# A change to a kernel

A Trainium2 kernel in raw Bass. Each change is traced through the code before it is run; then its result is given, and at the end why.

## The inputs

From the reference program:

~~~python
kernel_name = 'mk_adaln_ffn_d1_seqx_r4_0e0580'
~~~

The reference program's inputs, by name, type and shape:

~~~text
x: float32 [128, 64, 512]
cond_1024: float32 [128, 256]
L0_cond_W3: float32 [256, 512]
L0_cond_b3: float32 [512]
L0_cond_W2: float32 [512, 512]
L0_cond_b2: float32 [512]
L0_ffn_gate_w: float32 [64, 512]
L0_ffn_w_gate: float32 [64, 512, 352]
L0_ffn_w_up: float32 [64, 512, 352]
L0_ffn_w_down: float32 [64, 352, 512]
L0_ffn_sw_gate: float32 [512, 704]
L0_ffn_sw_up: float32 [512, 704]
L0_ffn_sw_down: float32 [704, 512]
~~~

## The kernel

This version passes the check below. Parts that the changes do not touch are left out, as marked.

~~~python
import concourse.bass as bass
from concourse import mybir
from contextlib import ExitStack
F32 = mybir.dt.float32
F32R = mybir.dt.float32r
I32 = mybir.dt.int32
ALU = mybir.AluOpType
ACT = mybir.ActivationFunctionType
AX = mybir.AxisListType.X
P = 128
TOPK = 6
CAP = 64
SQ = 32
EXP_UNDERFLOW = -87.3365447
TAKEN = 5.0
SENTINEL = 1.0
def adaln_moe_ffn_kernel(nc, x, cond, W3, b3, W2, b2, gate_w, w_gate, w_up, w_down,
                         sw_gate, sw_up, sw_down, out):
    B, N, D = x.shape
    T = B * N
    Q = cond.shape[1]
    E, _, I = w_gate.shape
    IS = sw_gate.shape[1]
    CH = 512
    NCH = T // CH
    J = CH // P
    KC = D // P
    QC = Q // P
    BPT = P // N
    BPC = CH // N
    NT = IS // P
    TAIL = IS - NT * P
    KT = NT + 1
    GT = 2 * NT + 1
    ROW = D + E
    IT = -(-I // P)
    ITAIL = I - (IT - 1) * P
    NP = E // 2
    NR = CAP // 8
    ND = NCH // 2
    PPC = NP // ND
    GU_SHARE, FIRST_EXPERTS, EXPERTS_APART = 12 / 17, 2.0, 2.7
# ... lines 43 to 45 left out
    table = nc.dram_tensor("table", [T + CAP, ROW], F32, kind="Internal").ap()
    hT = nc.dram_tensor("hT", [ND, P, KC * CH], F32, kind="Internal").ap()
    def chunk_of(v):
        return 2 * v + 1 if v < ND else 2 * (v - ND)
    ctx = ExitStack()
    with ctx:
        arena_bytes = 207 * 1024 + 512
        ctx.enter_context(nc.sbuf_tensor("arena", [P, arena_bytes // 4], F32))
        base = nc.sbuf_base - arena_bytes
        class Place:
            def __init__(self, at):
                self.at = at
            def __call__(self, name, shape, dt=F32):
                n = 4
                for s in shape[1:]:
                    n *= s
                t = nc.alloc_sbuf_tensor_at(name, shape, dt, offset=self.at)
                self.at += -(-n // 32) * 32
                assert self.at <= base + arena_bytes, (name, self.at - base)
                return t
        def sem(name):
            return ctx.enter_context(nc.semaphore(name))
# ... lines 68 to 98 left out
        ez = keep("ez", [P, J, E])
# ... lines 100 to 107 left out
        cand = keep("cand", [P, CAP + CH])
        route_end = keep.at
        lg = keep("lg", [P, J, E])
# ... lines 111 to 116 left out
        ssum = keep("ssum", [P, J])
# ... lines 118 to 147 left out
        w2s = st("w2s", [P, KC, D])
        xmh1 = st("xmh1", [P, KC, CH], F32R)
        xml1 = st("xml1", [P, KC, CH], F32R)
        assert st.at <= a_end
        gu_in = Place(gu_at)("gu_in", [P, GT, 2, KC, P])
# ... lines 153 to 157 left out
        gws = cs("gws", [E, KC, P])
        zrows = hrow[0:CAP, :, :].rearrange("p b c -> p (b c)")
        bank = [ctx.enter_context(nc.psum_tensor(f"bank{i}", [P, 512], F32)) for i in range(8)]
        class Sems:
# ... lines 162 to 181 left out
            xml_ready = sem("xml_ready")
            cond_filled = sem("cond_filled")
            cond_taken = sem("cond_taken")
            hT_stored = sem("hT_stored")
            h_loaded = sem("h_loaded")
            hh_ready = sem("hh_ready")
            hl_ready = sem("hl_ready")
            rows_taken = sem("rows_taken")
            rows_stored = sem("rows_stored")
            lraw_filled = sem("lraw_filled")
            lraw_taken = sem("lraw_taken")
            logits_filled = sem("logits_filled")
            route_step = sem("route_step")
            z_ready = sem("z_ready")
            exp_ready = sem("exp_ready")
            ranks_ready = sem("ranks_ready")
            scores_ready = sem("scores_ready")
            ranksT_filled = sem("ranksT_filled")
            merge_step = sem("merge_step")
            final_step = sem("final_step")
            gu_filled = sem("gu_filled")
            silu_ready = sem("silu_ready")
            prod_ready = sem("prod_ready")
            ah_ready = sem("ah_ready")
            al_ready = sem("al_ready")
            down_filled = sem("down_filled")
            down_taken = sem("down_taken")
            rank_step = sem("rank_step")
            slots_filled = sem("slots_filled")
            slots_ready = sem("slots_ready")
            rowsT_filled = sem("rowsT_filled")
# ... lines 213 to 235 left out
        def wait(eng, semaphore, value):
            if value > 0:
                eng.wait_ge(semaphore, value)
        def rows_of(w, q):
            return w[q * P:(q + 1) * P, :].rearrange("(k j) i -> j k i", j=SQ)
# ... lines 241 to 265 left out
        SPLITS = splits_before[len(pieces)]
        assert (GT + J) % 3 == 0
        def xm_tile(t, j):
            return t[:, :, j * P:(j + 1) * P]
        def xm_place(n, j):
            return (prod if (n == 0 or n % 2 == 1) and j >= 2 else xm)[:, j % 2, :]
        def split_x(n):
            return (xmh1, xml1) if n == 1 else (xmh, xml)
        def x_bank(n, j):
            return bank[((3, 4, 0, 1), (2, 3, 4, 0))[n][j] if n < 2 else 3 + j % 2]
        def x_free(n, j):
            if n == 0:
                return 6 + 2 * j if j < 2 else 8 + 2 * (j - 1)
            return 3 * (J * n + j - j % 2) + 4 + 2 * (j % 2)
        def cond_bank(n, oc):
            return bank[(5, 6, 1, 5)[oc] if n == 0 else 5 + oc % 2]
        def lraw_bank(n):
            return bank[7 if n == 0 else 5]
        def logits_bank(n):
            return bank[7] if n == 0 else bank[3] if n % 2 == 0 else bank[6]
        def second_stage():
            done, p, turned = 0.0, 0, 0
            for v in range(ND, 2 * ND):
                for n in range(GT + J):
# ... lines 290 to 293 left out
                    if p <= NP and done >= FIRST_EXPERTS + p * EXPERTS_APART:
                        yield "experts", p, 0
                        p += 1
                    elif turned < p and turned < NP and done >= FIRST_EXPERTS + (turned + 0.5) * EXPERTS_APART:
                        yield "turn", turned, 0
                        turned += 1
            assert p == NP + 1 and turned == NP
        sums, after_scatter, after_add = 0, {}, {}
        for kind, n, j in second_stage():
            if kind == "experts" and n > 0:
                sums += 2
                after_scatter[n - 1] = sums
            if kind == "down" and n < 2 * ND - 1 and j % 2 == 1:
                sums += 1
                after_add[n, j // 2] = sums
        SUMS = sums
        def down_place(v, j):
            return outst2[:, j % 2, :] if v >= ND and j >= 2 else outst[:, j % 2, :]
        MERGE_STEPS = 1 + 2 * NR
        ROUTE_STEPS = 6
        LAST = NCH - 1
        block = ctx.enter_context(nc.Block())
        @block.sync
        def _(sp):
            def load_x(n):
                if n >= 2:
                    sp.wait_ge(s.xt_filled, J * (n - 1))
                if n == 0:
                    for j in range(J):
                        sp.dma_start(x32[:, 0, j, :], xf[j * P:(j + 1) * P, :]).then_inc(x_begun[j], 16)
                else:
                    sp.dma_start(x32[:, n % 2, :, :], xf[n * CH:(n + 1) * CH, :].rearrange(
                        "(j p) d -> p j d", p=P)).then_inc(x_loaded[n % 2], 16)
            def keep_x(n):
                sp.dma_start(of[n * CH:(n + 1) * CH, :].rearrange("(p r) d -> p (r d)", p=P),
                             xf[n * CH:(n + 1) * CH, :].rearrange("(p r) d -> p (r d)", p=P)).then_inc(s.x_kept, 16)
            def store_hT(u):
                sp.wait_ge(s.cond_taken, KC * (2 * u + 1))
                sp.dma_start(hT[u], h32[:, :, :].rearrange("p k t -> p (k t)")).then_inc(s.hT_stored, 16)
            def load_hT(u):
                sp.wait_ge(s.hT_stored, 16 * (u + 1))
                if u == 0:
                    sp.wait_ge(s.rows_taken, KC * NCH)
                sp.wait_ge(s.hh_ready, KC * (NCH + u))
                sp.wait_ge(s.hl_ready, KC * (NCH + u))
                sp.dma_start(h32[:, :, :].rearrange("p k t -> p (k t)"), hT[u]).then_inc(s.h_loaded, 16)
            def store_rows(n):
                sp.wait_ge(s.rows_taken, KC * (n + 1))
                for a in range(4):
                    sp.dma_start(table[n * CH:(n + 1) * CH, a * P:(a + 1) * P].rearrange("(b i) c -> i b c", i=SQ),
                                 hrow[a * SQ:(a + 1) * SQ, :, :]).then_inc(s.rows_stored, 16)
            def store_scores(n):
                sp.wait_ge(s.scores_ready, n + 1)
                sp.dma_start(table[n * CH:(n + 1) * CH, D:ROW].rearrange("(j p) r -> p j r", p=P),
                             sc[:, n % 2, :, :]).then_inc(scores_stored[n % 2], 16)
            def load_xr(v, j):
                wait(sp, out_stored[j % 2], 16 * (2 * v + j // 2))
                if v == 0 and j < 2:
                    sp.wait_ge(s.piece_split_l, splits_before[1])
                    sp.wait_ge(s.cond_filled, 2 * KC)
                at = chunk_of(v) * CH + j * P
                sp.dma_start(outst[:, j % 2, :], xf[at:at + P, :]).then_inc(xr_loaded[j % 2], 16)
            def store_out(v, j):
                sp.wait_ge(s.down_taken, J * v + j + 1)
                at = chunk_of(v) * CH + j * P
                sp.dma_start(of[at:at + P, :], outst[:, j % 2, :]).then_inc(out_stored[j % 2], 16)
            gv = w_gate.rearrange("e (p kc) n -> e p (kc n)", kc=KC)
            uv = w_up.rearrange("e (p kc) n -> e p (kc n)", kc=KC)
            def load_gate(p):
                wait(sp, s.egate_filled, p - 1)
                for e in range(2):
                    sp.dma_start(wg[p % 2][e][:, :], gv[p + NP * e]).then_inc(gate_in[p % 2][e], 16)
            def load_up(p):
                wait(sp, s.eup_filled, p - 1)
                for e in range(2):
                    sp.dma_start(wu[p % 2][e][:, :], uv[p + NP * e]).then_inc(up_in[p % 2][e], 16)
            def load_down(p):
                wait(sp, s.edown_filled, p)
                for e in range(2):
                    src = w_down[p + NP * e]
                    sp.dma_start(wd[e][:, 0:IT - 1, :],
                                 src[0:(IT - 1) * P, :].rearrange("(i p) d -> p i d", p=P)).then_inc(down_in[e], 16)
                    sp.dma_start(wd[e][0:ITAIL, IT - 1, :], src[(IT - 1) * P:I, :]).then_inc(down_in[e], 16)
# ... lines 377 to 384 left out
            def load_piece(n):
                for src, dst in pieces[n][0]:
                    sp.dma_start(dst, src).then_inc(piece_loaded[n], 16)
# ... lines 388 to 394 left out
            sp.wait_ge(s.zero_rows, 1)
            sp.dma_start(table[T:T + CAP, :], zrows[:, 0:ROW]).then_inc(s.pads_stored, 16)
            sp.dma_start(of[T:T + CAP, :], zrows[:, 0:D]).then_inc(s.pads_stored, 16)
            for n in range(3, len(pieces) - 2):
                load_piece(n)
# ... lines 400 to 404 left out
            def body(i):
                a, b, c, d = 2 * i, 2 * i + 1, 2 * i + 2, 2 * i + 3
                if i > 0:
                    if c < NCH:
                        load_x(c)
                    store_out(i - 1, 2)
                    load_xr(i - 1, 3)
                if i == 0:
                    load_x(d)
                    load_xr(i, 0)
                    load_xr(i, 1)
                    keep_x(0)
                    store_scores(a)
                    store_rows(b)
                else:
                    store_scores(a)
                    store_rows(b)
                    store_out(i - 1, 3)
                    if c < NCH:
                        load_x(d)
                    load_xr(i, 0)
                    load_xr(i, 1)
                store_scores(b)
                if c < NCH:
                    store_hT(c // 2)
                    store_out(i, 0)
                    load_xr(i, 2)
                    store_rows(c)
                    store_out(i, 1)
                    keep_x(c)
# ... lines 435 to 440 left out
            load_up(0)
            sp.wait_ge(s.logits_filled, NCH)
            load_gate(1)
            load_up(1)
# ... lines 445 to 477 left out
        def _(pool):
# ... lines 479 to 486 left out
            def gather(p):
                wait(pool, s.y_ready, p - 2)
                nc.gpsimd.indirect_dma_start(
                    out=hg[p % 3][:, :], out_offset=None, in_=table,
                    in_offset=bass.IndirectOffsetOnAxis(ap=idx_pair[:, p:p + 1], axis=0)).then_inc(gathered[p % 3], 16)
            def scatter(p):
                pool.wait_ge(s.y_ready, p + 1)
                for e, idx in ((0, idx_pair[0:CAP, p:p + 1]), (1, idx_hi[:, p:p + 1])):
                    wait(pool, s.added, 16 * (after_scatter[p] - 2 + e))
                    nc.gpsimd.indirect_dma_start(
                        out=of, out_offset=bass.IndirectOffsetOnAxis(ap=idx, axis=0),
                        in_=ysc[p % 3][e * CAP:(e + 1) * CAP, :], in_offset=None,
                        compute_op=ALU.add).then_inc(s.added, 16)
            def add_out(v, half):
                pool.wait_ge(s.down_taken, J * v + 2 * half + 2)
                pool.wait_ge(s.added, 16 * (after_add[v, half] - 1))
                at = chunk_of(v) * CH + 2 * half * P
                nc.gpsimd.dma_start(of[at:at + 2 * P, :].rearrange("(j p) d -> p j d", p=P),
                                    (outst2 if half else outst)[:, :, :],
                                    accum_op=ALU.add).then_inc(s.added, 16)
# ... lines 507 to 527 left out
        def _(act):
            def copy(o, i):
                return nc.scalar.activation(o, i, ACT.Copy)
            def split_xm(n, j):
                if j == 0:
                    wait(act, s.cond_filled, KC * n if n > 1 else 0)
                act.wait_ge(s.xm_ready, J * n + j + 1)
                copy(xm_tile(split_x(n)[0], j), xm_place(n, j).rearrange("p (k t) -> p k t", k=KC)).then_inc(s.xmh_ready, 1)
            def take_cond(n, oc):
                act.wait_ge(s.cond_filled, KC * n + oc + 1)
                wait(act, s.rows_taken, KC * (n - 1) + oc + 1)
                wait(act, s.hl_ready, KC * (n - 1) + oc + 1)
                if oc == 0:
                    wait(act, s.lraw_filled, n)
                    wait(act, s.gu_filled, GT * (n // 2))
                    wait(act, s.hT_stored, 16 * ((n + 1) // 2))
                nc.scalar.activation(h32[:, oc, :], cond_bank(n, oc)[:, :], ACT.Relu,
                                     bias=b2c[:, oc:oc + 1]).then_inc(s.cond_taken, 1)
                act.wait_ge(s.cond_taken, KC * n + oc + 1)
                copy(hh[:, oc, :], h32[:, oc, :]).then_inc(s.hh_ready, 1)
            def take_lraw(n):
                act.wait_ge(s.lraw_filled, n + 1)
                wait(act, s.logits_filled, n)
                copy(lsb[:, :], lraw_bank(n)[:, :]).then_inc(s.lraw_taken, 1)
            def exp_scores(n):
                act.wait_ge(s.z_ready, n + 1)
                wait(act, s.scores_ready, n)
                nc.scalar.activation(ez[:, :, :], z[:, :, :], ACT.Exp).then_inc(s.exp_ready, 1)
            def silu(v, i):
                t = min(2 * i, GT - 1)
                act.wait_ge(s.gu_filled, GT * v + t + 1)
                wait(act, s.al_ready, KT * v + i - 1)
                m = TAIL if i == NT else P
                nc.scalar.activation(prod[0:m, i % 2, :], bank[t % 3][0:m, :], ACT.Silu).then_inc(s.silu_ready, 1)
            def split_a(v, i):
                if i == 0:
                    wait(act, s.down_filled, J * v)
                    if v == 0:
                        act.wait_ge(s.piece_split_l, splits_before[1])
                act.wait_ge(s.prod_ready, KT * v + i + 1)
                m = TAIL if i == NT else P
                copy(ah[0:m, i, :], prod[0:m, i % 2, :]).then_inc(s.ah_ready, 1)
            def split_piece(n, parts=None):
                act.wait_ge(piece_loaded[n], 16 * len(pieces[n][0]))
                for h_part, _, src in pieces[n][1][parts or slice(None)]:
                    copy(h_part, src).then_inc(s.piece_split_h, 1)
            act.wait_ge(s.condT_filled, 1)
            copy(condT[:, :, :], bank[5][:, 0:QC * B].rearrange("p (k b) -> p k b", k=QC)).then_inc(s.condT_ready, 1)
            act.wait_ge(s.bias_loaded, 16 * (1 + P // SQ))
            act.wait_ge(s.q_filled, 1)
            for fc in range(KC):
                op = nc.scalar.activation(qT[:, fc, :], bank[6][:, fc * B:(fc + 1) * B], ACT.Relu,
# ... lines 580 to 585 left out
            split_xm(0, 3)
            act.wait_ge(s.gateT_filled, 1)
            copy(gw2[:, :, 0:E], bank[7][:, 0:KC * E].rearrange("p (k e) -> p k e", k=KC)).then_inc(s.gw2_ready, 1)
            take_cond(0, 0)
            take_cond(0, 1)
# ... lines 591 to 595 left out
            take_cond(0, 3)
            split_piece(1)
            split_piece(2)
            take_lraw(0)
            def body(i):
                a, b, c, d = 2 * i, 2 * i + 1, 2 * i + 2, 2 * i + 3
                v, more = i, 2 * i + 2 < NCH
                for oc in range(KC):
                    take_cond(b, oc)
                    if i == 0:
                        split_piece(3 + oc)
                    elif oc == 0:
                        exp_scores(a)
                take_lraw(b)
                if more:
                    split_xm(c, 0)
                silu(v, 0)
                if more:
                    split_xm(c, 1)
                split_a(v, 0)
                if i == 0:
                    exp_scores(a)
                silu(v, 1)
                if 0 < i < ND - 1:
                    split_xm(c, 2)
                elif i > 0:
                    exp_scores(b)
                split_a(v, 1)
                if 0 < i < ND - 1:
                    split_xm(c, 3)
                silu(v, 2)
                if i == 0:
                    split_xm(c, 2)
                    split_xm(c, 3)
                split_a(v, 2)
                silu(v, 3)
                if i == 0:
                    split_piece(7)
                split_a(v, 3)
                if i == 0:
                    split_piece(8)
                silu(v, 4)
                split_a(v, 4)
                silu(v, 5)
                split_a(v, 5)
                if more:
                    exp_scores(b)
                    take_cond(c, 0)
                    take_cond(c, 1)
                    take_cond(c, 2)
                    take_cond(c, 3)
                    split_xm(d, 0)
                    split_xm(d, 1)
                    split_xm(d, 2)
                    split_xm(d, 3)
                    take_lraw(c)
            for i in range(ND):
                body(i)
            def split_h(u):
                act.wait_ge(s.h_loaded, 16 * (u + 1))
                act.wait_ge(s.gu_filled, GT * (ND + u))
                for k in range(KC):
                    copy(hh[:, k, :], h32[:, k, :]).then_inc(s.hh_ready, 1)
            def take_rowsT(p):
                if p < NP:
                    act.wait_ge(s.rowsT_filled, p + 1)
                    copy(hgt[:, :, :], bank[5][:, :].rearrange("p (k t) -> p k t", k=KC)).then_inc(s.rowsT_ready, 1)
            def silu_expert(p):
                act.wait_ge(s.egate_filled, p + 1)
                wait(act, s.eact_ready, p)
                nc.scalar.activation(esilu[:, :], bank[3][:, 0:I], ACT.Silu).then_inc(s.esilu_ready, 1)
            split_h(0)
            for kind, n, j in second_stage():
                if kind == "gate_up":
                    if j % 2 == 0:
                        silu(n, j // 2)
                    if j % 2 == 1 or j == GT - 1:
                        split_a(n, j // 2)
                    if j == GT - 1 and n + 1 < 2 * ND:
# ... lines 675 to 682 left out
        def _(dve):
            def lower(o, full, high):
                return nc.vector.tensor_tensor(o, full, high.bitcast(F32), ALU.subtract)
            def xt(n, j):
                return x_bank(n, j)[:, :].rearrange("p (k b t) -> p k b t", k=KC, b=BPT)
            def sum_xt(n, j, at):
                dve.wait_ge(s.xt_filled, J * n + j + 1)
                nc.vector.reduce_sum(vsum[:, at, :, :], xt(n, j), AX).then_inc(s.vsum_step, 1)
            def scale_xt(n, j, at):
                def xm4(q):
                    return xm_place(n, j + q).rearrange("p (k b t) -> p k b t", k=KC, b=BPT)
                def of_batches(t, q):
                    first_batch = n * BPC + (j + q) * BPT
                    return t[:, :, first_batch:first_batch + BPT]
                def spread(t):
                    return t.unsqueeze(3).to_broadcast([P, KC, BPT, N])
# ... lines 699 to 717 left out
            def take_xt(n, j):
                dve.wait_ge(s.xm_ready, J * n + j)
                for q in range(2):
                    sum_xt(n, j + q, q)
                scale_xt(n, j, 0)
            def split_xm(n, j):
                dve.wait_ge(s.xmh_ready, J * n + j + 1)
                high, low = split_x(n)
                lower(xm_tile(low, j), xm_place(n, j).rearrange("p (k t) -> p k t", k=KC),
                      xm_tile(high, j)).then_inc(s.xml_ready, 1)
            def take_rows(n, oc):
                dve.wait_ge(s.cond_taken, KC * n + oc + 1)
                if oc == 0:
                    wait(dve, s.rows_stored, 64 * n)
                nc.vector.transpose(hrow[:, :, oc * SQ:(oc + 1) * SQ],
                                    h32[:, oc, :].rearrange("p (b i) -> p b i", i=SQ)).then_inc(s.rows_taken, 1)
            def split_piece(n, parts=slice(None)):
                for k in range(*parts.indices(len(pieces[n][1]))):
                    h_part, l_part, src = pieces[n][1][k]
                    dve.wait_ge(s.piece_split_h, splits_before[n] + k + 1)
                    lower(l_part, src, h_part).then_inc(s.piece_split_l, 1)
            def split_h(n, oc):
                dve.wait_ge(s.hh_ready, KC * n + oc + 1)
                lower(hl[:, oc, :], h32[:, oc, :], hh[:, oc, :]).then_inc(s.hl_ready, 1)
            def product(v, i):
                t = min(2 * i + 1, GT - 1)
                dve.wait_ge(s.gu_filled, GT * v + t + 1)
                dve.wait_ge(s.silu_ready, KT * v + i + 1)
                m, up0 = (TAIL, TAIL) if i == NT else (P, 0)
                nc.vector.tensor_tensor(prod[0:m, i % 2, :], bank[t % 3][up0:up0 + m, :], prod[0:m, i % 2, :],
                                        ALU.mult).then_inc(s.prod_ready, 1)
            def split_a(v, i):
                dve.wait_ge(s.ah_ready, KT * v + i + 1)
                if i < NT:
                    lower(al[:, i, :], prod[:, i % 2, :], ah[:, i, :]).then_inc(s.al_ready, 1)
                else:
                    lower(ah[TAIL:P, NT, :], prod[0:TAIL, i % 2, :], ah[0:TAIL, NT, :]).then_inc(s.al_ready, 1)
            def take_down(v, j):
                dve.wait_ge(s.down_filled, J * v + j + 1)
                if v < ND or v == 2 * ND - 1:
                    if v < ND:
                        dve.wait_ge(xr_loaded[j % 2], 16 * (2 * v + j // 2 + 1))
                    else:
                        dve.wait_ge(last_loaded[j], 16)
                    nc.vector.tensor_tensor(down_place(v, j), bank[(GT + j) % 3][:, :], down_place(v, j),
                                            ALU.add).then_inc(s.down_taken, 1)
                else:
                    if v > ND:
                        dve.wait_ge(s.added, 16 * after_add[v - 1, j // 2])
                    elif j < 2:
                        dve.wait_ge(out_stored[j % 2], 32 * ND)
                    nc.vector.tensor_copy(down_place(v, j), bank[(GT + j) % 3][:, :]).then_inc(s.down_taken, 1)
            step = [0]
            def link(op):
                step[0] += 1
                op.then_inc(s.route_step, 1)
                dve.wait_ge(s.route_step, step[0])
            def route(n):
                parts = logits_bank(n)[:, :].rearrange("p (j h e) -> p h j e", j=J, h=2)
                dve.wait_ge(s.logits_filled, n + 1)
                link(nc.vector.tensor_copy(lg[:, :, :], parts[:, 1, :, :]))
                link(nc.vector.tensor_tensor(lg[:, :, :], parts[:, 0, :, :], lg[:, :, :], ALU.add))
                for j in range(J):
                    op = nc.vector.max(top[:, j, :], lg[:, j, :])
                link(op)
                nc.vector.tensor_tensor(pick[:, :, 0:TOPK], top[:, :, 0:TOPK],
                                        top[:, :, 0:1].to_broadcast([P, J, TOPK]), ALU.subtract)
                wait(dve, s.exp_ready, n)
                link(nc.vector.tensor_tensor(z[:, :, :], lg[:, :, :], top[:, :, 0:1].to_broadcast([P, J, E]), ALU.subtract))
                nc.vector.tensor_scalar(zx[:, :, 0:E], z[:, :, :], EXP_UNDERFLOW, None, ALU.max).then_inc(s.z_ready, 1)
                link(nc.vector.tensor_scalar(pick[:, :, 0:TOPK], pick[:, :, 0:TOPK], EXP_UNDERFLOW, None, ALU.max))
                for j in range(J):
                    op = nc.vector.match_replace(marked[:, j, :], pick[:, j, :], zx[:, j, :], TAKEN)
                link(op)
                wait(dve, s.ranksT_filled, n // 2)
                for j in range(J):
                    at = n * J + j
                    op = nc.vector.tensor_scalar(ranks[:, n % 2, j, :], marked[:, j, 0:E], TAKEN - 1.0,
                                                 tokrank[:, at:at + 1], ALU.is_ge, ALU.mult)
                op.then_inc(s.ranks_ready, 1)
            def score(n):
                dve.wait_ge(s.exp_ready, n + 1)
                link(nc.vector.reduce_sum(ssum[:, :], ez[:, :, :], AX))
                link(nc.vector.reciprocal(rsum[:, :], ssum[:, :]))
                wait(dve, scores_stored[n % 2], 16 * (n // 2))
                nc.vector.tensor_tensor(sc[:, n % 2, :, :], ez[:, :, :],
                                        rsum[:, :].unsqueeze(2).to_broadcast([P, J, E]),
                                        ALU.mult).then_inc(s.scores_ready, 1)
            def take_ranksT(i):
                dve.wait_ge(s.ranksT_filled, i + 1)
                wait(dve, s.merge_step, MERGE_STEPS * i)
                nc.vector.tensor_copy(cand[:, CAP:CAP + CH], bank[7][:, :]).then_inc(s.merge_step, 1)
            def merge(i, r):
                eight = first[:, 8 * r:8 * r + 8]
                dve.wait_ge(s.merge_step, MERGE_STEPS * i + 1 + 2 * r)
                nc.vector.max(eight, cand[:, :]).then_inc(s.merge_step, 1)
                dve.wait_ge(s.merge_step, MERGE_STEPS * i + 2 + 2 * r)
                if r < NR - 1:
                    nc.vector.match_replace(cand[:, :], eight, cand[:, :], 0.0).then_inc(s.merge_step, 1)
                else:
                    nc.vector.tensor_copy(cand[:, 0:CAP], first[:, :]).then_inc(s.merge_step, 1)
            def merges(i, rounds):
                for r in rounds:
                    merge(i, r)
            def body(i):
                a, b, c, d = 2 * i, 2 * i + 1, 2 * i + 2, 2 * i + 3
                v, more = i, 2 * i + 2 < NCH
                if i > 0:
                    route(a)
# ... lines 827 to 839 left out
                if i in (1, 2):
                    merges(i - 1, (2, 3, 4) if i == 1 else (5, 6, 7))
                if not more:
                    last_half(i)
                    return
# ... lines 845 to 875 left out
                else:
                    route(b)
                    split_xm(c, 0)
                    product(v, 0)
                    split_xm(c, 1)
                    split_a(v, 0)
                    take_xt(c, 2)
                    product(v, 1)
                    split_xm(c, 2)
                    split_a(v, 1)
                    split_xm(c, 3)
                    product(v, 2)
                    if i == 1:
                        merges(0, (5, 6))
                    else:
                        take_ranksT(i)
                    split_a(v, 2)
                    if i == 1:
                        merge(0, 7)
                        take_ranksT(i)
                    else:
                        merge(i, 0)
                        merge(i, 1)
                    product(v, 3)
                    if i > 1:
                        merge(i, 2)
                    split_a(v, 3)
                    merge(i, 3 if i > 1 else 0)
                    product(v, 4)
                    merge(i, 4 if i > 1 else 1)
                    split_a(v, 4)
                    product(v, 5)
# ... lines 908 to 910 left out
                    split_h(c, 0)
                    split_h(c, 1)
                    take_xt(d, 2)
                    split_h(c, 2)
                    split_h(c, 3)
                for j in range(J):
                    split_xm(d, j)
                take_down(v, 0)
                for oc in range(KC):
                    take_rows(c, oc)
                take_down(v, 1)
                if i == 0:
                    take_ranksT(i)
                    merges(i, (0, 1))
                else:
                    merges(i, (2, 3) if i == 1 else (5, 6))
                take_down(v, 2)
                if i > 0:
                    merge(i, 4 if i == 1 else 7)
            def last_half(i):
                b, v = 2 * i + 1, i
                route(b)
                product(v, 0)
                split_a(v, 0)
                score(b)
                take_ranksT(i)
                product(v, 1)
                merge(i, 0)
                split_a(v, 1)
                merge(i, 1)
                merge(i, 2)
                product(v, 2)
                merge(i, 3)
                split_a(v, 2)
                merge(i, 4)
                merge(i, 5)
                product(v, 3)
                merge(i, 6)
# ... lines 949 to 963 left out
            def combine():
                done = [0]
                def then(op):
                    done[0] += 1
                    op.then_inc(s.final_step, 1)
                    dve.wait_ge(s.final_step, done[0])
                dve.wait_ge(s.merge_step, MERGE_STEPS * ND)
                nc.vector.tensor_copy(both[:, 0:CAP], first[0:E, :])
                then(nc.vector.tensor_copy(both[:, CAP:2 * CAP], first[E:P, :]))
                for r in range(NR):
                    eight = final[:, 8 * r:8 * r + 8]
                    then(nc.vector.max(eight, both[:, :]))
                    if r < NR - 1:
                        then(nc.vector.match_replace(both[:, :], eight, both[:, :], 0.0))
            def slot_ranks():
                done = [0]
                def then(op):
                    done[0] += 1
                    op.then_inc(s.rank_step, 1)
                    dve.wait_ge(s.rank_step, done[0])
                for half in range(2):
                    op = nc.vector.tensor_copy(firstp[:, half * CAP:(half + 1) * CAP], final[half * NP:(half + 1) * NP, :])
                then(op)
                then(nc.vector.scalar_tensor_tensor(out=slotp[:, :], in0=firstp[:, :], scalar=0.0, in1=slot_no[:, :],
                                                    op0=ALU.is_equal, op1=ALU.mult))
                nc.vector.tensor_tensor(slotp[:, :], slotp[:, :], firstp[:, :], ALU.subtract).then_inc(s.rank_step, 1)
            def slot_rows():
                dve.wait_ge(s.slots_filled, 1)
                nc.vector.tensor_scalar(idx_pair[:, :], bank[5][:, 0:NP], float(T), None, ALU.add)
                nc.vector.tensor_scalar(idx_hi[:, :], bank[5][0:CAP, NP:2 * NP], float(T), None,
                                        ALU.add).then_inc(s.slots_ready, 1)
            nc.vector.memset(zrows[:, 0:ROW], 0.0).then_inc(s.zero_rows, 1)
            nc.vector.memset(cand[:, 0:CAP], 0.0).then_inc(s.presets, 1)
            nc.vector.memset(pick[:, :, TOPK:8], SENTINEL).then_inc(s.presets, 1)
            nc.vector.memset(zx[:, :, E:E + 2], SENTINEL).then_inc(s.presets, 1)
# ... lines 999 to 1028 left out
            def product_expert(p):
                dve.wait_ge(s.esilu_ready, p + 1)
                dve.wait_ge(s.eup_filled, p + 1)
                wait(dve, s.eactT_filled, p)
                nc.vector.tensor_tensor(eact[:, :], bank[4][:, 0:I], esilu[:, :], ALU.mult).then_inc(s.eact_ready, 1)
            def take_eactT(p):
                dve.wait_ge(s.eactT_filled, p + 1)
                wait(dve, s.edown_filled, p)
                nc.vector.tensor_copy(eactT[:, 0:IT - 1, :],
                                      bank[7][:, 0:(IT - 1) * P].rearrange("p (i t) -> p i t", t=P))
                nc.vector.tensor_copy(eactT[0:ITAIL, IT - 1, :],
                                      bank[7][0:ITAIL, (IT - 1) * P:IT * P]).then_inc(s.eactT_ready, 1)
            def scale_y(p):
                if p < 0:
                    return
                dve.wait_ge(s.edown_filled, p + 1)
                if p >= 3:
                    dve.wait_ge(s.added, 16 * after_scatter[p - 3])
                for e in range(2):
                    rows = slice(e * CAP, (e + 1) * CAP)
                    at = D + e * NP + p
                    op = nc.vector.tensor_scalar(ysc[p % 3][rows, :], bank[6][rows, :],
                                                 hg[p % 3][rows, at:at + 1], None, ALU.mult)
                op.then_inc(s.y_ready, 1)
# ... lines 1053 to 1068 left out
        def _(pe):
            def three(o, st_h, st_l, mv_h, mv_l, first_mm, last_mm):
                nc.tensor.matmul(o, st_h, mv_h, start=first_mm, stop=False)
                nc.tensor.matmul(o, st_h, mv_l, start=False, stop=False)
                return nc.tensor.matmul(o, st_l, mv_h, start=False, stop=last_mm)
            def transpose_x(n, j):
                if n == 0:
                    pe.wait_ge(x_begun[j], 16)
                elif j == 0:
                    pe.wait_ge(x_loaded[n % 2], 16 * (n // 2 + n % 2))
                    wait(pe, s.z_ready, n - 1 if n > 2 else 0)
                if n == 1 and j > 0:
                    pe.wait_ge(s.vsum_step, x_free(0, j - 1))
# ... lines 1082 to 1089 left out
            def cond_tile(n, oc):
# ... lines 1091 to 1094 left out
                if oc == 1:
                    wait(pe, s.z_ready, n if n % 2 == 0 else n - 1)
                pe.wait_ge(s.cond_taken, KC * n + max(oc - 1, 0))
                high, low = split_x(n)
                for k in range(KC):
# ... lines 1100 to 1103 left out
            def cond_half(oc, half):
                pe.wait_ge(s.xmh_ready, 2 * half + 2)
                pe.wait_ge(s.xml_ready, 2 * half + 2)
                pe.wait_ge(s.piece_split_l, oc + 1)
                wait(pe, s.cond_taken, oc - 2)
                t = slice(half * (CH // 2), (half + 1) * (CH // 2))
                for k in range(KC):
                    cols = slice(oc * P, (oc + 1) * P)
                    op = three(cond_bank(0, oc)[:, t], w2h[:, k, cols], w2l[:, k, cols], xmh[:, k, t], xml[:, k, t],
                               k == 0, k == KC - 1)
                if half == 1:
                    op.then_inc(s.cond_filled, 1)
            def logits_raw(n):
                pe.wait_ge(s.hh_ready, KC * (n + 1))
                pe.wait_ge(s.cond_taken, KC * n + 3)
                if n == 0:
                    pe.wait_ge(s.gw2_ready, 2)
                o = lraw_bank(n)
                for k in range(KC):
                    nc.tensor.matmul(o[:, :], gw2[:, k, :], hh[:, k, :], start=(k == 0), stop=False)
                for k in range(KC):
                    pe.wait_ge(s.hl_ready, KC * n + k + 1)
                    op = nc.tensor.matmul(o[:, :], gw2[:, k, :], hl[:, k, :], start=False, stop=(k == KC - 1))
                op.then_inc(s.lraw_filled, 1)
            def logits(n):
                pe.wait_ge(s.lraw_taken, n + 1)
                if n > 0 and n % 2 == 0:
                    pe.wait_ge(s.xm_ready, J * (n + 2) - 1)
                elif n > 0:
                    pe.wait_ge(s.cond_taken, KC * (n + 1))
                for j in range(J):
                    op = nc.tensor.transpose(logits_bank(n)[:, j * P:(j + 1) * P], lsb[:, j * P:(j + 1) * P],
                                             ident[:, :])
                op.then_inc(s.logits_filled, 1)
            def gu_tile(v, t):
                if t == 0:
# ... lines 1140 to 1146 left out
                else:
                    u = t - 3
                    if u % 2 == 0:
                        pe.wait_ge(s.silu_ready, KT * v + u // 2 + 1)
                    else:
                        pe.wait_ge(s.prod_ready, KT * v + u // 2 + 1)
                for k in range(KC):
                    op = three(bank[t % 3][:, :], gu[:, t, 0, k, :], gu[:, t, 1, k, :], hh[:, k, :], hl[:, k, :],
                               k == 0, k == KC - 1)
                op.then_inc(s.gu_filled, 1)
            def ranksT(i):
                pe.wait_ge(s.ranks_ready, 2 * i + 2)
                wait(pe, s.merge_step, MERGE_STEPS * (i - 1) + 1 if i > 0 else 0)
                for half in range(2):
                    for jj in range(J // 2):
                        c = (half * (J // 2) + jj) * P
                        op = nc.tensor.transpose(
                            bank[7][:, c:c + P],
                            ranks[:, half, 2 * jj:2 * jj + 2, :].rearrange("p j e -> p (j e)"), ident[:, :])
                op.then_inc(s.ranksT_filled, 1)
            def down_tile(v, j):
                if j == 0 and v == 0:
                    pe.wait_ge(s.piece_split_l, SPLITS)
                if j == 3:
                    pe.wait_ge(s.down_taken, J * v + 1)
# ... lines 1172 to 1214 left out
            def body(i):
                a, b, c, d = 2 * i, 2 * i + 1, 2 * i + 2, 2 * i + 3
                v, more = i, 2 * i + 2 < NCH
                cond_tile(b, 0)
                if i > 0:
                    logits(a)
                cond_tile(b, 1)
                if i == 0:
                    logits_raw(a)
                cond_tile(b, 2)
                cond_tile(b, 3)
                if i > 0:
                    down_tile(v - 1, 3)
                if more:
                    transpose_x(c, 0)
                if more:
                    transpose_x(c, 1)
                if i == 0:
                    logits(a)
                logits_raw(b)
                for t in range(GT):
                    gu_tile(v, t)
                    if t == (2 if i == 0 else 0):
                        logits(b)
                    if more and t == 2:
                        transpose_x(c, 2)
                        transpose_x(c, 3)
                    if i > 0 and t == (5 if more else 2):
                        ranksT(i)
                if more:
                    transpose_x(d, 0)
                    transpose_x(d, 1)
                    cond_tile(c, 0)
                    cond_tile(c, 1)
                    if i > 0:
                        transpose_x(d, 2)
                        transpose_x(d, 3)
                    cond_tile(c, 2)
                    cond_tile(c, 3)
                    if i == 0:
                        ranksT(i)
                        transpose_x(d, 2)
                        transpose_x(d, 3)
                    down_tile(v, 0)
                    logits_raw(c)
                    down_tile(v, 1)
                    down_tile(v, 2)
            for i in range(ND):
                body(i)
            def rowsT(p):
                if p >= NP:
                    return
                pe.wait_ge(gathered[p % 3], 16 * (p // 3 + 1))
                wait(pe, s.rowsT_ready, p)
                v = hg[p % 3][:, 0:D].rearrange("t (p k) -> t k p", k=KC)
                for k in range(KC):
                    op = nc.tensor.transpose(bank[5][:, k * P:(k + 1) * P], v[:, k, :], ident[:, :])
                op.then_inc(s.rowsT_filled, 1)
            def expert_gate_up(p):
# ... lines 1274 to 1276 left out
                if p == 0:
                    pe.wait_ge(s.z_ready, NCH)
                    pe.wait_ge(s.xm_ready, J * NCH)
                for w, o, came, free, filled in ((wg, bank[3], gate_in, s.esilu_ready, s.egate_filled),
# ... lines 1281 to 1290 left out
            def actT(p):
                pe.wait_ge(s.eact_ready, p + 1)
                wait(pe, s.eactT_ready, p)
                for it in range(IT):
                    m = ITAIL if it == IT - 1 else P
                    op = nc.tensor.transpose(bank[7][0:m, it * P:(it + 1) * P], eact[:, it * P:it * P + m], ident[:, :])
                op.then_inc(s.eactT_filled, 1)
# ... lines 1298 to 1311 left out
            def experts(p):
                expert_down(p - 1)
                expert_gate_up(p)
            def turn(p):
                actT(p)
                rowsT(p + 1)
# ... lines 1318 to 1338 left out
_INS = ['x', 'cond_1024', 'L0_cond_W3', 'L0_cond_b3', 'L0_cond_W2', 'L0_cond_b2', 'L0_ffn_gate_w',
        'L0_ffn_w_gate', 'L0_ffn_w_up', 'L0_ffn_w_down', 'L0_ffn_sw_gate', 'L0_ffn_sw_up', 'L0_ffn_sw_down']
def kernel(**inputs):
# ... lines 1342 to 1347 left out
    for name in _INS:
        a = _np.ascontiguousarray(inputs[name])
        arrays[f"in_{name}_dram"] = a
        args.append(nc.dram_tensor(f"in_{name}_dram", a.shape, _mybir.dt.from_np(a.dtype), kind="ExternalInput").ap())
    b, n, d = inputs['x'].shape
    args.append(nc.dram_tensor("out_0_dram", (b * n + CAP, d), _mybir.dt.float32, kind="ExternalOutput").ap())
# ... lines 1354 to 1357 left out
~~~

## The check

Each version is built for the chip and then run in the instruction-level simulator with its race detector on. The run must end, and the outputs must be finite and agree with the reference within bounds. A version can fail by a data race, a semaphore race, a deadlock, NaN or inf, wrong values, a read of memory that it has not written, or a refusal by the build. The simulator fills memory that was never written with NaN and refuses most reads of bytes that still belong to an earlier tile. The race detector takes semaphore waits and drains, with what follows from them, as order. Queue order serves between TensorE's matmuls and transposes, except in the row-tile case below; on another engine it does not order a compute instruction's write after an earlier compute instruction's read, whatever the distance. It also counts as data races, when nothing orders them, two engines on one PSUM bank and 32-partition quadrant, reads included; two matmuls from different row tiles of one tiling mode into one bank and quadrant; and two Pool instructions in which different Q7 cores both read or both write the same 16 partitions, the cores being counted from each operand's start partition. A wait on an engine's compute instruction covers its earlier compute instructions. Most reads of SBUF or PSUM bytes last written under another tensor's name are refused, padding included.

## Change 1, to the kernel above

~~~diff
--- before.py
+++ after.py
@@ -191,12 +191,14 @@
             lraw_filled = sem("lraw_filled")
             lraw_taken = sem("lraw_taken")
             logits_filled = sem("logits_filled")
+            llow_ready = sem("llow_ready")
             route_step = sem("route_step")
             z_ready = sem("z_ready")
             exp_ready = sem("exp_ready")
             ranks_ready = sem("ranks_ready")
             scores_ready = sem("scores_ready")
             ranksT_filled = sem("ranksT_filled")
+            cand_ready = sem("cand_ready")
             merge_step = sem("merge_step")
             final_step = sem("final_step")
             gu_filled = sem("gu_filled")
@@ -309,7 +311,7 @@
         SUMS = sums
         def down_place(v, j):
             return outst2[:, j % 2, :] if v >= ND and j >= 2 else outst[:, j % 2, :]
-        MERGE_STEPS = 1 + 2 * NR
+        MERGE_STEPS = 2 * NR
         ROUTE_STEPS = 6
         LAST = NCH - 1
         block = ctx.enter_context(nc.Block())
@@ -549,10 +551,21 @@
                 act.wait_ge(s.lraw_filled, n + 1)
                 wait(act, s.logits_filled, n)
                 copy(lsb[:, :], lraw_bank(n)[:, :]).then_inc(s.lraw_taken, 1)
+            def take_low(n):
+                act.wait_ge(s.logits_filled, n + 1)
+                wait(act, s.z_ready, n)
+                parts = logits_bank(n)[:, :].rearrange("p (j h e) -> p h j e", j=J, h=2)
+                copy(lg[:, :, :], parts[:, 1, :, :]).then_inc(s.llow_ready, 1)
+            def take_ranks(i):
+                act.wait_ge(s.ranksT_filled, i + 1)
+                wait(act, s.merge_step, MERGE_STEPS * i)
+                copy(cand[:, CAP:CAP + CH], bank[7][:, :]).then_inc(s.cand_ready, 1)
             def exp_scores(n):
                 act.wait_ge(s.z_ready, n + 1)
                 wait(act, s.scores_ready, n)
-                nc.scalar.activation(ez[:, :, :], z[:, :, :], ACT.Exp).then_inc(s.exp_ready, 1)
+                for j in range(J):
+                    op = nc.scalar.activation(ez[:, j, :], z[:, j, :], ACT.Exp, accum_out=ssum[:, j:j + 1])
+                op.then_inc(s.exp_ready, 1)
             def silu(v, i):
                 t = min(2 * i, GT - 1)
                 act.wait_ge(s.gu_filled, GT * v + t + 1)
@@ -605,11 +618,17 @@
                     if i == 0:
                         split_piece(3 + oc)
                     elif oc == 0:
+                        take_low(a)
+                    elif oc == 1:
                         exp_scores(a)
                 take_lraw(b)
+                if i == 0:
+                    take_low(a)
                 if more:
                     split_xm(c, 0)
                 silu(v, 0)
+                if i > 0:
+                    take_low(b)
                 if more:
                     split_xm(c, 1)
                 split_a(v, 0)
@@ -628,9 +647,14 @@
                     split_xm(c, 2)
                     split_xm(c, 3)
                 split_a(v, 2)
+                if i > 1 or not more:
+                    take_ranks(i)
                 silu(v, 3)
                 if i == 0:
+                    take_low(b)
                     split_piece(7)
+                if i == 1:
+                    take_ranks(i)
                 split_a(v, 3)
                 if i == 0:
                     split_piece(8)
@@ -648,6 +672,8 @@
                     split_xm(d, 1)
                     split_xm(d, 2)
                     split_xm(d, 3)
+                    if i == 0:
+                        take_ranks(i)
                     take_lraw(c)
             for i in range(ND):
                 body(i)
@@ -774,8 +800,7 @@
                 dve.wait_ge(s.route_step, step[0])
             def route(n):
                 parts = logits_bank(n)[:, :].rearrange("p (j h e) -> p h j e", j=J, h=2)
-                dve.wait_ge(s.logits_filled, n + 1)
-                link(nc.vector.tensor_copy(lg[:, :, :], parts[:, 1, :, :]))
+                dve.wait_ge(s.llow_ready, n + 1)
                 link(nc.vector.tensor_tensor(lg[:, :, :], parts[:, 0, :, :], lg[:, :, :], ALU.add))
                 for j in range(J):
                     op = nc.vector.max(top[:, j, :], lg[:, j, :])
@@ -797,21 +822,18 @@
                 op.then_inc(s.ranks_ready, 1)
             def score(n):
                 dve.wait_ge(s.exp_ready, n + 1)
-                link(nc.vector.reduce_sum(ssum[:, :], ez[:, :, :], AX))
                 link(nc.vector.reciprocal(rsum[:, :], ssum[:, :]))
                 wait(dve, scores_stored[n % 2], 16 * (n // 2))
                 nc.vector.tensor_tensor(sc[:, n % 2, :, :], ez[:, :, :],
                                         rsum[:, :].unsqueeze(2).to_broadcast([P, J, E]),
                                         ALU.mult).then_inc(s.scores_ready, 1)
-            def take_ranksT(i):
-                dve.wait_ge(s.ranksT_filled, i + 1)
-                wait(dve, s.merge_step, MERGE_STEPS * i)
-                nc.vector.tensor_copy(cand[:, CAP:CAP + CH], bank[7][:, :]).then_inc(s.merge_step, 1)
             def merge(i, r):
                 eight = first[:, 8 * r:8 * r + 8]
+                if r == 0:
+                    dve.wait_ge(s.cand_ready, i + 1)
+                wait(dve, s.merge_step, MERGE_STEPS * i + 2 * r)
+                nc.vector.max(eight, cand[:, :]).then_inc(s.merge_step, 1)
                 dve.wait_ge(s.merge_step, MERGE_STEPS * i + 1 + 2 * r)
-                nc.vector.max(eight, cand[:, :]).then_inc(s.merge_step, 1)
-                dve.wait_ge(s.merge_step, MERGE_STEPS * i + 2 + 2 * r)
                 if r < NR - 1:
                     nc.vector.match_replace(cand[:, :], eight, cand[:, :], 0.0).then_inc(s.merge_step, 1)
                 else:
@@ -887,12 +909,9 @@
                     product(v, 2)
                     if i == 1:
                         merges(0, (5, 6))
-                    else:
-                        take_ranksT(i)
                     split_a(v, 2)
                     if i == 1:
                         merge(0, 7)
-                        take_ranksT(i)
                     else:
                         merge(i, 0)
                         merge(i, 1)
@@ -920,7 +939,6 @@
                     take_rows(c, oc)
                 take_down(v, 1)
                 if i == 0:
-                    take_ranksT(i)
                     merges(i, (0, 1))
                 else:
                     merges(i, (2, 3) if i == 1 else (5, 6))
@@ -933,7 +951,6 @@
                 product(v, 0)
                 split_a(v, 0)
                 score(b)
-                take_ranksT(i)
                 product(v, 1)
                 merge(i, 0)
                 split_a(v, 1)
@@ -1156,7 +1173,7 @@
                 op.then_inc(s.gu_filled, 1)
             def ranksT(i):
                 pe.wait_ge(s.ranks_ready, 2 * i + 2)
-                wait(pe, s.merge_step, MERGE_STEPS * (i - 1) + 1 if i > 0 else 0)
+                wait(pe, s.cand_ready, i)
                 for half in range(2):
                     for jj in range(J // 2):
                         c = (half * (J // 2) + jj) * P
~~~

### Trace

1. The diff, hunk by hunk.
- New semaphores `llow_ready` and `cand_ready`.
- `MERGE_STEPS` goes from `1 + 2 * NR` to `2 * NR`, that is 17 to 16 (NR = 64/8 = 8).
- ACT gains `take_low` (logits bank to `lg`) and `take_ranks` (bank 7 to `cand[:, CAP:]`). `exp_scores` becomes J activations with `accum_out=ssum`.
- The ACT `body` places `take_low(a)`, `take_low(b)` and `take_ranks(i)`, and for i > 0 moves `exp_scores(a)` from oc 0 to oc 1.
- DVE `route` loses its `logits_filled` wait and its first copy. `score` loses `reduce_sum`, and `take_ranksT` is removed with its three calls.
- `merge` waits `cand_ready` at r = 0 and renumbers its `merge_step` waits.
- PE `ranksT` waits `cand_ready` >= i instead of a `merge_step` value.

2. Sizes. In `route` the bank's 512 columns split as j=4, h=2, e=E, so E = 64. In `body` the last calls are `silu(v, 5)` and `split_a(v, 5)`, so KT = 6, NT = 5 and GT = 11; `(GT + J) % 3` = 0 agrees. ND is set by T, but the last trip is always the one where `more` is false.

3. `lg`: can ACT overwrite it while DVE still reads chunk n-1? `take_low(n)` runs `wait(act, s.z_ready, n)`. The increment sits on the `zx` op, issued after the link that waits on the z subtraction, the last reader of `lg`. DVE then reads `lg` and the bank only after `llow_ready` >= n+1. Both engines read the logits bank, but in sequence, so there is no bank collision. Rewrites of that bank wait on `z_ready` in `transpose_x` (j = 0, n > 2), in `cond_tile` (oc = 1) and in `expert_gate_up`; each follows both reads. That closes `lg` and its banks.

4. `exp_scores`: four activations write `ez[:, j, :]` and `ssum[:, j:j+1]`, with the increment on the last. The Trainium skill gives ScalarE an accumulator output that sums along the free dim, so column j gets batch tile j's sum. Overwriting `ssum` and `ez` waits `scores_ready` >= n, whose increment follows the reciprocal's link. A wait on the last activation covers the three earlier ones. `ssum` is written in full before `reciprocal` reads it.

5. `merge` counts. Each i adds 8 max and 8 replace/copy increments, 16 in all. `merge(i, r)` waits 16i+2r, then 16i+1+2r; `combine` waits 16*ND. These agree. `cand[:, 0:CAP]` at i = 0 comes from the DVE memset. The later links in `route` wait on DVE's own later instructions, which covers that memset. `take_ranks(i)` waits `merge_step` >= 16i, so all readers of the previous `cand` have finished.

6. Bank 7: `ranksT(i)` waits `cand_ready` >= i, meaning ACT's copy i-1 has finished reading. `actT(0)` follows `eact_ready`, produced by DVE after its merges, which followed `cand_ready`. Closed.

7. Now order along the queues, trip i = 0. ACT's `take_low(0)` follows `take_lraw(1)`, which needs `logits_raw(1)`. Where DVE places `route(0)` against `split_h(1, ...)` is in the left-out part of its `body`, so nothing is concluded there. `take_ranks(0)` follows `split_xm(3, 3)`; PE issues `ranksT(0)` before `transpose_x(d, 2)` and `transpose_x(d, 3)`. DVE's first merge comes after `take_down(0, 1)`. No cycle in the printed lines.

8. Trip i = 1. DVE's printed order is `product(v, 2)`, `merges(0, (5, 6))`, `split_a(v, 2)`, `merge(0, 7)`, `product(v, 3)`, `split_a(v, 3)`, `merge(1, 0)`. ACT's is `split_a(1, 2)`, `silu(1, 3)`, `take_ranks(1)`, `split_a(1, 3)`. `take_ranks(1)` needs `merge_step` 16, that is `merge(0, 7)`, which precedes `product(1, 3)`. `ranksT(1)` comes after gu tile 5, while `silu(1, 3)` needs tile 6, so it has been issued by then. `merge(1, 0)` comes after `take_ranks(1)` in the dependency order. Closed.

9. A middle trip, i > 1 with `more`. ACT runs `split_a(v, 2)`, `take_ranks(i)`, `silu(v, 3)`. DVE runs `product(v, 2)`, `split_a(v, 2)`, `merge(i, 0)`. `split_a(v, 2)` on ACT needs `product(v, 2)`, which stands ahead of `merge(i, 0)`, so it can proceed. `route(b)` on DVE needs `take_low(b)`, after `silu(v, 0)`. That needs gu tile 0, and PE places `logits(b)` right after tile 0, so no product is needed. `split_xm(c, 0)` on ACT needs `xm_ready`; the part of DVE's body that takes chunk c's first tiles is left out, but DVE's own `split_xm(c, 0)` directly follows `route(b)`, so they precede it.

10. The last trip, `more` false. DVE calls `last_half(i)`, whose printed order is `route(b)`, `product(v, 0)`, `split_a(v, 0)`, `score(b)`, `product(v, 1)`, `merge(i, 0)`, `split_a(v, 1)`, `merge(i, 1)`, `merge(i, 2)`, `product(v, 2)`. Does `merge(i, 0)` get its data before `product(v, 2)`? It now waits `dve.wait_ge(s.cand_ready, i + 1)`.

11. The only instruction that raises `cand_ready` to i+1 is ACT's `take_ranks(i)`. On this trip ACT's order is `silu(v, 1)`, `exp_scores(b)`, `split_a(v, 1)`, `silu(v, 2)`, `split_a(v, 2)`, then `if i > 1 or not more: take_ranks(i)`. ACT's `split_a(v, 2)` executes `act.wait_ge(s.prod_ready, KT * v + i + 1)`, with tile index 2: 6v + 3. Products of this trip give 6v+1 and 6v+2 from tiles 0 and 1. The third increment is `product(v, 2)`.

12. Is there any other way out? `product(v, 2)` is behind `merge(i, 0)` on DVE's in-order queue, as the Trainium skill on TensorE states that VectorE and ScalarE are strict FIFO. `prod_ready` has no other increment in the printed lines. The order between `split_a(v, 1)` and `silu(v, 2)` on ACT does not matter: ACT reaches the 6v+3 wait and stops. DVE stops at `cand_ready`, holding v*6+2 products. Before the change, `take_ranksT(i)` ran on DVE itself and needed only PE's `ranksT`, issued after gu tile 2. The middle trips escape because there the first merge stands behind `product(v, 2)`.

13. Weighing. The copies, sums, banks and counters hold in the printed lines. On the last first-stage trip ACT waits for `product(v, 2)` and DVE waits for `take_ranks(i)`, a closed two-engine cycle independent of timing. No race or wrong value was found that would be met before it. The forecast is a run that stops in the last `body`, before any expert work can follow.

Verdict before the run: it deadlocks (chance of passing: 3 in 100).

### Result

The version deadlocked.

~~~text
DeadlockException: Deadlock detected!
simulate(): machine quiescent with 41 timeline(s) still parked — deadlock:
  core 0 I-2435: parked on SemWait { wait: SyncWait { sync_type: semaphore, id: 144, ant_name: Some("prod_ready"), wait_mode: sem_ge_imm, wait_value: Some(45), wait_reg: None }, receive_overhead_ns: 8 }
  core 0 I-4893: parked on SemWait { wait: SyncWait { sync_type: semaphore, id: 139, ant_name: Some("cand_ready"), wait_mode: sem_ge_imm, wait_value: Some(8), wait_reg: None }, receive_overhead_ns: 11 }
  core 0 I-505: parked on SemWait { wait: SyncWait { sync_type: semaphore, id: 148, ant_name: Some("down_taken"), wait_mode: sem_ge_imm, wait_value: Some(29), wait_reg: None }, receive_overhead_ns: 0 }
  core 0 I-908: parked on SemWait { wait: SyncWait { sync_type: semaphore, id: 151, ant_name: Some("slots_ready"), wait_mode: sem_ge_imm, wait_value: Some(1), wait_reg: None }, receive_overhead_ns: 8 }
  core 0 I-9137: parked on SemWait { wait: SyncWait { sync_type: semaphore, id: 144, ant_name: Some("prod_ready"), wait_mode: sem_ge_imm, wait_value: Some(45), wait_reg: None }, receive_overhead_ns: 29 }
[cut]
~~~

## Trying a fix

Steps 10 to 12 found this fault. ACT's I-2435 is likely the parked `prod_ready` wait for 45, that is 6 * 7 + 3 or `product(7, 2)`; DVE waits for `cand_ready` 8 before `merge(7, 0)`. The message is cut. `take_ranks(7)` must precede ACT's `split_a(7, 2)`; after `split_a(7, 1)` it needs only `product(7, 1)`.

~~~diff
--- before.py
+++ after.py
@@ -641,4 +641,6 @@
                     exp_scores(b)
                 split_a(v, 1)
+                if not more:
+                    take_ranks(i)
                 if 0 < i < ND - 1:
                     split_xm(c, 3)
@@ -648,5 +650,5 @@
                     split_xm(c, 3)
                 split_a(v, 2)
-                if i > 1 or not more:
+                if i > 1 and more:
                     take_ranks(i)
                 silu(v, 3)
~~~

ACT now reaches `take_ranks(7)` with `product(7, 1)` done, ahead of `merge(7, 0)` on DVE. `ranksT(7)` needs `route(15)` and `cand_ready` 7, and PE issues it after tile 2, before the tiles `silu(7, 2)` needs. The old merges end in trip 6. Counts stay at 16 steps and one `cand_ready` per trip. The remaining risk is a left-out use of `ROUTE_STEPS` or of reused memory, or a race that the deadlock hid; a pass is likely. Chance of passing: 86 in 100.

The patched version passed the check.

The run confirms that the cycle is gone and that no race or second fault shows in the simulator; the patched version was not run on a chip. The patch cures the fault and keeps the copy on ACT. `silu(7, 2)` now stands behind that copy. After `silu(v, 2)`, before `split_a(v, 2)`, would serve too. Of "it needs only `product(7, 1)`": true among products, but `take_ranks(7)` also waits for `ranksT_filled` 8 and `merge_step` 112.

## Why change 1 failed

The deciding rule is in-order queues: the Trainium skill's TensorE page calls VectorE and ScalarE strict FIFO, and the waits come from the code. Before the change the copy and its first merge stood on one queue, DVE's, so the copy waited for no product queued behind that merge. A chip would hang too (not run).

The trace in hindsight. The forecast was right, by the real cause; steps 10 to 12 decided it, and the message gives v = 7.

Step 1 says `take_ranksT` is removed "with its three calls"; the diff removes four call sites: two around `split_a(v, 2)`, one under `if i == 0`, one in `last_half`. Step 12 says the old copy "needed only PE's `ranksT`"; it also ran `wait(dve, s.merge_step, MERGE_STEPS * i)`, met by DVE's own earlier merges, so the finding stands. Step 3's list of rewrites behind `z_ready` does not fit chunk 0: its logits are in bank 7, which `ranksT(0)` rewrites after `ranks_ready` 2. That too follows both reads, so no race arises there.

Steps 7 and 9 lean on left-out parts of DVE's `body`. The park at trip 7 settles that the earlier trips pass their waits. The passing run of the patched version bears out, for the simulator, the findings of steps 3 to 6.

To carry over. When a step moves from one in-order engine to another, check for each call site, the last trip's separate body included, that the wait placed ahead of it on the new engine is not met by work queued behind its consumer on the old one.
